# A change to a kernel

A Trainium2 kernel in raw Bass. Each change is traced through the code before it is run; then its result is given, and at the end why.

## The inputs

From the reference program:

~~~python
kernel_name = 'mk_vit_tower_d1_tok_img768_r4_075182'
~~~

The reference program's inputs, by name, type and shape:

~~~text
x: float32 [16, 3, 112, 112]
L0_tok_W_lin: float32 [192, 768]
L0_tok_b_lin: float32 [192]
L0_attn_Wqkv: float32 [576, 192]
L0_attn_Wp: float32 [192, 192]
L0_attn_bp: float32 [192]
L0_attn_w_q: float32 [12, 16]
L0_attn_w_k: float32 [12, 16]
L0_ffn_w_router: float32 [192, 8]
L0_ffn_wi: float32 [8, 192, 768]
L0_ffn_wo: float32 [8, 768, 192]
~~~

## The kernel

This version passes the check below. Parts that the changes do not touch are left out, as marked.

~~~python
from contextlib import ExitStack
import numpy as np
import concourse.bass as bass
from concourse import mybir
F32 = mybir.dt.float32
F32R = mybir.dt.float32r
BF16 = mybir.dt.bfloat16
ALU = mybir.AluOpType
ACT = mybir.ActivationFunctionType
AX = mybir.AxisListType
IMAGES, N_TOK, D = 16, 49, 192
PATCH = 768
KT = PATCH // 128
HEADS, HD = 12, 16
SCALE = float(HD) ** -0.5
EPS = 1e-5
E, F, CAP = 8, 768, 30
G, S = 8, 98
GH = G // 2
TH = GH * S
DA, DB = 128, 64
FT = F // 128
HS = GH * CAP
SLOTS = G * CAP
EC = E * CAP
NB = 12
B_COLS = 4 * N_TOK
A_COLS = 2 * B_COLS
QKV_J = DA + DB + DB + DB
QKV_W = 3 * QKV_J
SMALL = {}
def _place(name, width, at=[0]):
    SMALL[name] = (at[0], width)
    at[0] += width
# ... lines 35 to 41 left out
SMALL_FIRST = SMALL["wqk"][0] + SMALL["wqk"][1]
# ... lines 43 to 46 left out
_place("router_b", E)
_place("tri", S)
_place("ones", S)
_place("rank", GH * E)
_place("iota", CAP)
SMALL_W = sum(w for _, w in SMALL.values())
WO = F
WEXP = WO + FT * D
def build(nc, x_in, wtok_in, wqkv_in, small_in, wexp_in, wexp_b_in, out):
    ctx = ExitStack()
    with ctx:
        def sb(name, shape, dt=F32, scope=ctx):
            return scope.enter_context(nc.sbuf_tensor(name, shape, dt))
        def sem(name):
            return ctx.enter_context(nc.semaphore(name))
        ps = ctx.enter_context(nc.psum_tensor("ps", [128, 8, 512], F32))
        small = sb("small", [128, SMALL_W])
        def const(name, rows=128):
            at, w = SMALL[name]
            return small[0:rows, at:at + w]
        filler = sb("filler", [128, 512], BF16)
        tri = sb("tri", [S, S], BF16)
        ones = sb("ones", [S, S], BF16)
        blk = sb("blk", [128, 4, 128])
        h = sb("h", [S, G, D])
# ... lines 72 to 78 left out
        ACT_NORMS = (3, 4, 5)
# ... lines 80 to 110 left out
        def attention_tensors(half, names):
            return {n: sb(f"{n}{half}", [128, NB, N_TOK], F32, early) for n in names}
# ... lines 113 to 140 left out
        wqkv_loaded = sem("wqkv_loaded")
        tables_loaded = sem("tables_loaded")
        qkv_hi = sem("qkv_hi")
        qkv_lo = sem("qkv_lo")
        biased = sem("biased")
        cast_ready = sem("cast_ready")
        blk_ready = sem("blk_ready")
        tok_ready = sem("tok_ready")
# ... lines 149 to 160 left out
        proj_ready = {j: sem(f"{j}_ready") for j in "qkv"}
        proj_held = {j: sem(f"{j}_held") for j in "qkv"}
        att_logits = [sem(f"att_logits{a}") for a in (1, 2)]
        att_max = [sem(f"att_max{a}") for a in (1, 2)]
# ... lines 165 to 203 left out
        wo_loaded = [sem(f"wo_loaded{i}") for i in range(2)]
        wi_hi = sem("wi_hi")
        wi_lo = sem("wi_lo")
        wi_b_lo = sem("wi_b_lo")
        wo_hi = sem("wo_hi")
        wo_lo = sem("wo_lo")
        hid_psum = sem("hid_psum")
        hid_hi = sem("hid_hi")
# ... lines 212 to 218 left out
        block = ctx.enter_context(nc.Block())
        def blocks(bank):
            quads = ps[:, bank:bank + 2, :].rearrange("p b (h c) -> p (b h) c", h=2)[:, 0:NB // 4, 0:B_COLS]
            return quads.rearrange("p b (s n) -> p b s n", n=N_TOK)
        def a_blocks(bank):
            return ps[:, bank, :].rearrange("p (h c) -> p h c", h=2)[:, :, 0:B_COLS]
        def quads(t):
            return t.rearrange("p (b s) n -> p b s n", b=NB // 4)
        def spread(col):
            return col.rearrange("p (b s) -> p b s", b=NB // 4).unsqueeze(3).broadcast_to([128, NB // 4, 4, N_TOK])
        def normed(g, norm):
            p = norm * GH + g // 2
            by_act = [n in ACT_NORMS for n in range(p + 1)]
            return (xn_by_act, xn_by_dve)[not by_act[p]], 2 * (by_act.count(by_act[p]) - 1) + g % 2 + 1
        EMBED_BANK = 0
        TURN_BANK = 2
        PROJ_BANK = {"q": (4, 0), "k": (6, 6), "v": (4, 0)}
        LOGIT_BANK = ((2, 2), (6, 6))
        OUT_BANK = (4, 0)
        DISP_BANK = (4, 6, 2)
        Y_BANK = (6, 0)
        MIX_BANK = 2
        COMBT_BANK = (2, 6)
        COMB7T_BANK = 4
        def y_banks(e):
            bank = Y_BANK[e == E - 1]
            return ps[0:HS, bank:bank + 2, :]
        def dispatched(g, part):
            return ps[:, DISP_BANK[g % 3] + part, 0:2 * EC].rearrange("p (k e c) -> p k e c", k=2, e=E)
        def slots_of(t, g):
            return t[:, :, :, g * CAP:g * CAP + CAP]
        @block.sync
        def _(sp):
            half_k = KT // 2
            wtok_v = wtok_in.rearrange("p (k d) -> p k d", k=KT)
            x_v = x_in.rearrange("c p (k t) -> c p k t", k=KT)
            for k in (0, half_k):
                sp.dma_start(wtok[:, k:k + half_k, :], wtok_v[:, k:k + half_k, :]).then_inc(wtok_loaded[k // half_k], 16)
                sp.dma_start(x[:, 0, k:k + half_k], x_v[0, :, k:k + half_k]).then_inc(x_loaded[k // half_k], 16)
            sp.dma_start(small[:, 0:SMALL_FIRST], small_in[:, 0:SMALL_FIRST]).then_inc(small_loaded, 16)
            sp.dma_start(x[:, 1], x_v[1]).then_inc(x_loaded[2], 16)
            sp.dma_start(x[:, 2], x_v[2]).then_inc(x_loaded[3], 16)
            sp.dma_start(wqkv[:].rearrange("p k d -> p (k d)"), wqkv_in).then_inc(wqkv_loaded, 16)
            sp.dma_start(x[:, 3], x_v[3]).then_inc(x_loaded[4], 16)
            sp.dma_start(small[:, SMALL_FIRST:], small_in[:, SMALL_FIRST:]).then_inc(tables_loaded, 16)
            def load_in(e):
                sp.dma_start(raw[:, e % 2, 0:WO], wexp_in[e, :, 0:WO]).then_inc(wi_loaded[e % 2], 16)
                sp.dma_start(raw_b[:, e % 2, :], wexp_b_in[e]).then_inc(wi_loaded[e % 2], 16)
            def load_out(e):
                sp.dma_start(raw[:, e % 2, WO:WEXP], wexp_in[e, :, WO:WEXP]).then_inc(wo_loaded[e % 2], 16)
            def move_y(e):
                sp.wait_ge(y_held, e + 1)
                dst = y_all[CAP * (e % 4):CAP * (e % 4) + CAP, e // 4].rearrange("c (h g) d -> c h g d", h=2)
                for g in range(GH):
                    sp.dma_start(dst[:, :, g, :], y[g * CAP:g * CAP + CAP, e % 2]).then_inc(y_moved[e % 2], 16)
            for e in range(2):
                load_in(e)
                load_out(e)
            for e in range(2, E):
                sp.wait_ge(wi_hi, e - 1)
                sp.wait_ge(wi_lo, e - 1)
                sp.wait_ge(wi_b_lo, e - 1)
                load_in(e)
                sp.wait_ge(wo_hi, e - 1)
                sp.wait_ge(wo_lo, e - 1)
                load_out(e)
                if e >= 3:
                    move_y(e - 3)
            for e in range(E - 3, E - 1):
                move_y(e)
            for p in range(G // 2):
                sp.wait_ge(res_ready, p + 1)
                rows = out[2 * p * S:2 * (p + 1) * S, :].rearrange("(g s) d -> s g d", g=2)
                sp.dma_start(rows, res[:, 2 * p:2 * p + 2, :]).then_inc(stored, 16)
            sp.wait_ge(stored, 16 * (G // 2))
        @block.tensor
        def _(pe):
            def mm(o, a, b, first, last):
                return nc.tensor.matmul(o, a, b, start=first, stop=last)
            def mm3(o, a, b, first, last):
                mm(o, a[0], b[0], first, False)
                mm(o, a[0], b[1], False, False)
                return mm(o, a[1], b[0], False, last)
            def embed(g):
                if g > 0 and g % 2 == 0:
                    pe.wait_ge(x_loaded[g // 2 + 1], 16)
                if g >= 2:
                    pe.wait_ge(added, g - 1)
                for k in range(KT):
                    if g == 0 and k % (KT // 2) == 0:
                        pe.wait_ge(wtok_loaded[k // (KT // 2)], 16)
                        pe.wait_ge(x_loaded[k // (KT // 2)], 16)
                    last = mm(ps[0:S, EMBED_BANK + g % 2, 0:D], x[:, g // 2, k, (g % 2) * S:(g % 2) * S + S],
                              wtok[:, k, :], k == 0, k == KT - 1)
                last.then_inc(tok_ready, 1)
            def embed_parts(g):
                pe.wait_ge(x_part_lo, g // 2 - 1)
                pe.wait_ge(wtok_lo, 1)
                pe.wait_ge(added, g - 1)
                for k in range(KT):
                    last = mm3(ps[0:S, EMBED_BANK + g % 2, 0:D],
                               [p[:, g // 2 - 2, k, (g % 2) * S:(g % 2) * S + S] for p in x_part],
                               [p[:, k, :] for p in wtok_part], k == 0, k == KT - 1)
                last.then_inc(tok_ready, 1)
            def transposed(g, done):
                b = TURN_BANK + g % 2
                nc.tensor.transpose(ps[0:DA, b, 0:S], xn[:, g, 0:DA], const("ident", S)[:, 0:S])
                nc.tensor.transpose(ps[0:DB, b, 128:128 + S], xn[:, g, DA:D], const("ident", S)[:, 0:S]).then_inc(done, 1)
            def turn(g):
                pe.wait_ge(*normed(g, 0))
                if g in (4, 5):
                    pe.wait_ge(att_shift[0], 1)
                elif g >= 2:
                    pe.wait_ge(xnt_lo_ready, g - 1)
                transposed(g, tr_ready)
            def project(j, half):
                bank = PROJ_BANK[j][half]
                pe.wait_ge(xnt_lo_ready, GH * (half + 1))
                if (j, half) == ("q", 1):
                    pe.wait_ge(added, G)
                elif (j, half) == ("k", 1):
                    pe.wait_ge(att_shift[1], 1)
                elif j == "v":
                    pe.wait_ge(proj_held["q"], half + 1)
                n = "qkv".index(j)
                if half == 0:
                    pe.wait_ge(qkv_lo, 1 if j == "q" else 3)
                w0 = QKV_J * n
                t0 = TH * half
                def product(o, at, tokens, first, last):
                    hi, lo = (t[:, :, w0 + at:w0 + at + 128] for t in (wqkv_hi, wqkv_lo))
                    x_a, x_b = [t[:, tokens] for t in xnt_a], xnt_b[:, tokens]
                    mm3(o, (hi[:, 0, :], lo[:, 0, :]), x_a, first, False)
                    mm(o, hi[:, 1, :], x_b, False, False)
                    return mm(o, lo[:, 1, :], x_b, False, last)
                product(a_blocks(bank), 0, slice(t0, t0 + A_COLS), True, True)
                o = ps[:, bank + 1, 0:B_COLS]
                product(o, DA + DB, slice(t0, t0 + B_COLS), True, False)
                product(o, DA, slice(t0 + B_COLS, t0 + A_COLS), False, True).then_inc(proj_ready[j], 1)
            def logits(stage, half):
                bank = LOGIT_BANK[stage][half]
                if stage == 0:
                    pe.wait_ge(blk_ready, 4)
                    pe.wait_ge(xnt_lo_ready, GH * (half + 1))
                    pe.wait_ge(proj_held["q"], half + 1)
                    src = att[half]["q"]
                else:
                    pe.wait_ge(proj_held["k"], half + 1)
                    pe.wait_ge(kq_ready, half + 1)
                    src = att[half]["w"]
                src = src[:].rearrange("p s n -> p (s n)")
                mm(a_blocks(bank), blk[:, 2 * stage, :], src[:, 0:A_COLS], True, True)
                mm(ps[:, bank + 1, 0:B_COLS], blk[:, 2 * stage + 1, :], src[:, A_COLS:], True,
                   True).then_inc(att_logits[stage], 1)
            def fill(n, bank=7):
                for _ in range(n):
                    mm(ps[:, bank, :], filler[:, 0:128], filler[:], True, True)
            def acc(o, a, b, first, last):
                return nc.tensor.matmul(o, a, b, start=first, stop=last, skip_group_check=True)
            def out_operands(t, g):
                t = t[:].rearrange("p s n -> p (s n)")
                r, c = DB * (g // 2), A_COLS + g % 2 * S
                return t[:, g * S:g * S + S], t[r:r + DB, c:c + S], r
            def residual_q(half):
                bank = OUT_BANK[half]
                pe.wait_ge(proj_held["v"], half + 1)
                for g in range(GH):
                    q_a, q_b, r = out_operands(att[half]["q"], g)
                    o = ps[0:S, bank + g // 2, g % 2 * D:g % 2 * D + D]
                    acc(o[:, 0:DA], q_a, const("ident"), g % 2 == 0, False)
                    acc(o[:, DA:D], q_b, const("ident")[r:r + DB, r:r + DB], False, False)
            def attention_out(half):
                bank = OUT_BANK[half]
                pe.wait_ge(u_ready, half + 1)
                for g in range(GH):
                    o = ps[0:S, bank + g // 2, g % 2 * D:g % 2 * D + D]
                    u_a, u_b, r = out_operands(att[half]["w"], g)
                    acc(o, u_a, const("wp_a"), False, False)
                    last = acc(o, u_b, const("wp_b")[r:r + DB, :], False, g % 2 == 1)
                    if g % 2 == 1:
                        last.then_inc(attn_out, 1)
            def turn2(g):
                pe.wait_ge(*normed(g, 1))
                if g < 2:
                    pe.wait_ge(att_shift[0], 2)
                else:
                    pe.wait_ge(xn2t_ready, g - 1)
                transposed(g, tr2_ready)
            def router(p):
                for gg in (2 * p, 2 * p + 1):
                    pe.wait_ge(xn2t_ready, gg + 1)
                    at = gg % GH * E
                    o = ps[0:S, OUT_BANK[p // 2], at:at + E]
                    mm(o, xn2t_a[:, gg, :], const("router_a"), True, False)
                    last = mm(o, xn2t_b[:, gg, :], const("router_b", DB), False, True)
                last.then_inc(router_ready, 1)
            def cumulate(half):
                bank = OUT_BANK[half] + 1
                pe.wait_ge(first_ready, half + 1)
                mm(ps[0:S, bank, 0:GH * E], tri[:], chosen[:, half, 0, :], True, True)
                mm(ps[0:S, bank, GH * E:2 * GH * E], ones[:], chosen[:, half, 0, :], True, False)
                pe.wait_ge(choice_ready, half + 1)
                mm(ps[0:S, bank, GH * E:2 * GH * E], tri[:], chosen[:, half, 1, :], False, True).then_inc(cum_ready, 1)
            def dispatch(g):
                pe.wait_ge(x_lo_ready, g // 2 + 1)
# ... lines 424 to 436 left out
            def turn_comb(half):
# ... lines 438 to 441 left out
                for q in range(4):
                    g = GH * half + q
                    b = COMBT_BANK[half] + q // 2
                    for s in range(2):
                        c = (q % 2 * 2 + s) * 128
                        rows = (HS, HS - CAP)[s]
                        last = nc.tensor.transpose(ps[0:rows, b, c:c + S], comb[:, g, s * HS:s * HS + rows],
                                                   const("ident", S)[:, 0:S])
                last.then_inc(combT_psum, 1)
            def turn_comb7():
                pe.wait_ge(comb7_ready, 2)
                for g in range(G):
                    last = nc.tensor.transpose(ps[0:HS, COMB7T_BANK + g // GH, g % GH * 128:g % GH * 128 + S],
                                               comb7[:, g // GH, g % GH * HS:g % GH * HS + HS], const("ident", S)[:, 0:S])
                last.then_inc(comb7T_psum, 1)
            def expert_in(e, pairs=range(FT // 2)):
                pe.wait_ge(wi_hi, e + 1)
                pe.wait_ge(wi_lo, e + 1)
                pe.wait_ge(wi_b_lo, e + 1)
                buf = e % 2
                for pair in pairs:
                    for t in range(2):
                        f = 2 * pair + t
                        o = ps[:, 3 * buf + pair, t * SLOTS:t * SLOTS + SLOTS]
                        mm3(o, [w[buf][:, p, f * 128:f * 128 + 128] for p in range(2)], [p[:, 0, e, :] for p in ei], True, False)
                        mm(o, w_b[buf][:, f * 128:f * 128 + 128], ei[0][:, 1, e, :], False, False)
                        last = mm(o, w_b[buf][:, f * 128:f * 128 + 128], ei[1][:, 1, e, :], False, True)
                    last.then_inc(hid_psum, 1)
            def expert_out(e, buf):
                pe.wait_ge(wo_hi, e + 1)
                pe.wait_ge(wo_lo, e + 1)
                pe.wait_ge(hid_hi, 3 * (e + 1))
                pe.wait_ge(hid_lo, 3 * (e + 1))
                for half in range(2):
                    bank = ps[0:HS, Y_BANK[e == E - 1] + half, 0:2 * D]
                    for f in range(FT):
                        cols = slice(half * HS, half * HS + HS)
                        wo = w[buf][:, :, WO + f * D:WO + f * D + D]
                        acc(bank.rearrange("p (h d) -> p h d", h=2), h_hi[buf][:, f, cols], wo, f == 0, False)
                        last = acc(bank[:, 0:D], h_lo[buf][:, f, cols], wo[:, 0, :], False, f == FT - 1)
                last.then_inc(y_psum, 1)
            def mixed(g):
                return ps[0:S, MIX_BANK + g // 2, g % 2 * 256:g % 2 * 256 + D]
            pe.wait_ge(filler_ready, 1)
            fill(8)
            embed(0)
            embed(1)
            embed(2)
            embed(3)
            pe.wait_ge(small_loaded, 16)
            turn(0)
            turn(1)
            embed_parts(4)
            turn(2)
            turn(3)
            embed_parts(5)
            project("q", 0)
            project("k", 0)
            logits(0, 0)
            embed_parts(6)
            embed_parts(7)
            turn(4)
            turn(5)
            project("v", 0)
            turn(6)
            turn(7)
            logits(1, 0)
            residual_q(0)
            project("q", 1)
            project("k", 1)
            logits(0, 1)
            project("v", 1)
            pe.wait_ge(tables_loaded, 16)
            attention_out(0)
            residual_q(1)
            logits(1, 1)
            pe.wait_ge(att_shift[1], 2)
            fill(3)
            pe.wait_ge(att_exp[1], 2)
            fill(5)
            turn2(0)
            turn2(1)
            fill(2)
            attention_out(1)
            turn2(2)
            turn2(3)
            router(0)
            router(1)
            fill(4)
            turn2(4)
            turn2(5)
            turn2(6)
            turn2(7)
            router(2)
            router(3)
            fill(3)
            pe.wait_ge(cast_ready, 2)
            cumulate(0)
            fill(6, 7)
            dispatch(0)
            pe.wait_ge(route_shift, 2)
            fill(1, 0)
            dispatch(1)
            fill(3, 0)
            cumulate(1)
            fill(2, 0)
            dispatch(2)
            fill(1, 0)
            dispatch(3)
            dispatch(4)
            dispatch(5)
            dispatch(6)
            dispatch(7)
            turn_comb(0)
            pe.wait_ge(ei_hi_ready, G)
            pe.wait_ge(ei_lo_ready[0], GH)
            pe.wait_ge(ei_lo_ready[1], GH)
            expert_in(0, (0,))
            turn_comb7()
            expert_in(0, (1,))
            turn_comb(1)
            pe.wait_ge(combT_ready, 1)
# ... lines 564 to 592 left out
        def _(act):
            def copy_turned(g, ready, to_a, to_b, bank, done, count):
                act.wait_ge(ready, count)
                nc.scalar.activation(to_a, ps[0:DA, bank, 0:S], ACT.Copy)
                nc.scalar.activation(to_b, ps[0:DB, bank, 128:128 + S], ACT.Copy).then_inc(done, 1)
            def hold(j, half):
                bank = PROJ_BANK[j][half]
                act.wait_ge(proj_ready[j], half + 1)
                nc.scalar.activation(quads(att[half][j][:]), blocks(bank), ACT.Copy).then_inc(proj_held[j], 1)
            def att_exps(stage, half):
                act.wait_ge(att_shift[stage], half + 1)
                e = att[half]["e"]
                nc.scalar.activation(e[:], e[:], ACT.Exp).then_inc(att_exp[stage], 1)
            def turned1(g):
                bank, cols = TURN_BANK + g % 2, slice(g * S, g * S + S)
                act.wait_ge(tr_ready, g + 1)
                nc.scalar.activation(xnt_a[0][:, cols], ps[0:DA, bank, 0:S], ACT.Copy)
                nc.scalar.activation(xnt_b[0:DB, cols], ps[0:DB, bank, 128:128 + S], ACT.Copy).then_inc(xnt_hi_ready, 1)
            def split_wtok():
                for half_k in range(2):
                    act.wait_ge(wtok_loaded[half_k], 16)
                nc.scalar.activation(wtok_part[0][:], wtok[:], ACT.Copy).then_inc(wtok_hi, 1)
            def split_patches(c):
                act.wait_ge(x_loaded[c + 1], 16)
                nc.scalar.activation(x_part[0][:, c - 2], x[:, c], ACT.Copy).then_inc(x_part_hi, 1)
            def split_qkv(j):
                cols = slice(QKV_J * j, QKV_J * j + QKV_J)
                nc.scalar.activation(wqkv_hi[:, :, cols], wqkv[:, :, cols], ACT.Copy).then_inc(qkv_hi, 1)
            def turned2(g):
                copy_turned(g, tr2_ready, xn2t_a[:, g, :], xn2t_b[:, g, :], TURN_BANK + g % 2, xn2t_ready, g + 1)
            def norm_apply(p):
                act.wait_ge(ln_bias_ready, p - ACT_NORMS[0] + 1)
                for i in range(2):
                    g = 2 * (p % GH) + i
                    nc.scalar.activation(xn[:, g, :], h[:, g, :], ACT.Identity, bias=ln_bias[:, g:g + 1],
                                         scale=rstd[:, g:g + 1]).then_inc(xn_by_act, 1)
            def split_x(p):
                act.wait_ge(*normed(2 * p + 1, 1))
                gs = slice(2 * p, 2 * p + 2)
                nc.scalar.activation(x_hi[:, gs, 0:D], xn[:, gs, :], ACT.Copy)
                nc.scalar.activation(x_hi[:, gs, D:], xn[:, gs, DA:], ACT.Copy).then_inc(x_hi_ready, 1)
            def route_exps(half):
                act.wait_ge(route_shift, half + 1)
                gs = slice(GH * half, GH * half + GH)
                nc.scalar.activation(ex[:, gs, :], shifted[:, gs, :], ACT.Exp).then_inc(route_exp, 1)
            def slots_hi(g):
                act.wait_ge(ei_hi_psum, g + 1)
                nc.scalar.activation(slots_of(ei[0], g), dispatched(g, 0), ACT.Copy).then_inc(ei_hi_ready, 1)
            def slots_lo(g):
                act.wait_ge(ei_lo_psum, g + 1)
                nc.scalar.activation(slots_of(ei[1], g), dispatched(g, 1), ACT.Copy).then_inc(ei_lo_ready[0], 1)
            def split_in(e):
                act.wait_ge(wi_loaded[e % 2], 2 * 16 * (e // 2 + 1))
                if e >= 2:
                    act.wait_ge(hid_psum, 3 * (e - 1))
                nc.scalar.activation(w_b[e % 2][0:DB, :], raw_b[:, e % 2, :], ACT.Copy)
                nc.scalar.activation(w[e % 2][:, 0, 0:WO], raw[:, e % 2, 0:WO], ACT.Copy).then_inc(wi_hi, 1)
            def split_out(e):
                act.wait_ge(wo_loaded[e % 2], 16 * (e // 2 + 1))
                if e >= 2:
                    act.wait_ge(y_psum, e - 1)
                nc.scalar.activation(w[e % 2][:, 0, WO:WEXP], raw[:, e % 2, WO:WEXP], ACT.Copy).then_inc(wo_hi, 1)
            def hidden_hi(e, pairs=range(FT // 2)):
                for pair in pairs:
                    act.wait_ge(hid_psum, 3 * e + pair + 1)
                    if e >= 2 and pair == 0:
                        act.wait_ge(y_psum, e - 1)
                    nc.scalar.activation(h_hi[e % 2][:, 2 * pair:2 * pair + 2, :],
                                         ps[:, 3 * (e % 2) + pair, 0:2 * SLOTS].rearrange("p (t s) -> p t s", t=2),
                                         ACT.Relu).then_inc(hid_hi, 1)
            def turned_comb(half):
                act.wait_ge(combT_psum, half + 1)
                for s in range(2):
                    rows = (HS, HS - CAP)[s]
                    src = ps[0:rows, COMBT_BANK[half]:COMBT_BANK[half] + 2, :]
                    src = src.rearrange("p b (g e s) -> p b g e s", g=2, e=2)[:, :, :, s, 0:S]
                    dst = combT[0:rows, GH * half:GH * half + GH, s, :].rearrange("p (b g) s -> p b g s", b=2)
                    last = nc.scalar.activation(dst, src, ACT.Copy)
                last.then_inc(combT_ready, 1)
            def turned_comb7():
                act.wait_ge(comb7T_psum, 1)
                src = ps[0:HS, COMB7T_BANK:COMB7T_BANK + 2, :].rearrange("p b (g s) -> p b g s", g=GH)[:, :, :, 0:S]
                nc.scalar.activation(comb7T[:].rearrange("p (b g) s -> p b g s", b=2), src, ACT.Copy)\
                    .then_inc(comb7T_ready, 1)
            def low_y(e):
                act.wait_ge(y_psum, e + 1)
                if e >= 1:
                    act.wait_ge(y_held, e)
                nc.scalar.activation(y_low[:], y_banks(e)[:, :, D:2 * D], ACT.Copy).then_inc(y_low_held, 1)
            split_wtok()
            split_patches(2)
            act.wait_ge(wqkv_loaded, 16)
            for j in range(3):
                split_qkv(j)
            turned1(0)
            turned1(1)
            split_patches(3)
            turned1(2)
            turned1(3)
            hold("q", 0)
            hold("k", 0)
            att_exps(0, 0)
            turned1(4)
            turned1(5)
            norm_apply(3)
            hold("v", 0)
            turned1(6)
            turned1(7)
            split_in(0)
            att_exps(1, 0)
            split_out(0)
            hold("q", 1)
            hold("k", 1)
            att_exps(0, 1)
            hold("v", 1)
            split_in(1)
            att_exps(1, 1)
            norm_apply(4)
            turned2(0)
            turned2(1)
            split_x(0)
            norm_apply(5)
            split_x(1)
            turned2(2)
            turned2(3)
            turned2(4)
            turned2(5)
            route_exps(0)
            turned2(6)
            turned2(7)
            split_x(2)
            split_x(3)
            route_exps(1)
            for g in range(4):
                slots_hi(g)
                slots_lo(g)
            for g in range(4, 8):
                slots_hi(g)
            turned_comb(0)
            hidden_hi(0, (0,))
            turned_comb7()
            hidden_hi(0, (1,))
            turned_comb(1)
            hidden_hi(0, (2,))
            for e in range(E - 1):
                if e + 2 < E:
                    split_in(e + 2)
                hidden_hi(e + 1)
                split_out(e + 1)
                low_y(e)
            low_y(E - 1)
        @block.vector
        def _(dve):
            def norm_stats(p):
                g0 = 2 * (p % GH)
                for i in range(2):
                    (embedded, attended)[p // GH](g0 + i)
                for i in range(2):
                    dve.wait_ge(added, 2 * p + i + 1)
                    nc.vector.bn_stats(stats[:, g0 + i, :], h[:, g0 + i, :]).then_inc(ln_stats, 1)
                for i in range(2):
                    dve.wait_ge(ln_stats, 2 * p + i + 1)
                    nc.vector.bn_aggr(moments[:, g0 + i, :], stats[:, g0 + i, :]).then_inc(ln_moments, 1)
            def norm_apply(p):
                dve.wait_ge(ln_rstd, p + 1)
                for i in range(2):
                    g = 2 * (p % GH) + i
                    nc.vector.tensor_scalar(xn[:, g, :], h[:, g, :], moments[:, g, 0:1], rstd[:, g:g + 1],
                                            ALU.subtract, ALU.mult).then_inc(xn_by_dve, 1)
            def turned1(g):
                bank, cols = TURN_BANK + g % 2, slice(g * S, g * S + S)
                dve.wait_ge(xnt_hi_ready, g + 1)
                nc.vector.tensor_tensor(xnt_a[1][:, cols], ps[0:DA, bank, 0:S], xnt_a[0][:, cols].bitcast(F32), ALU.subtract)
                nc.vector.tensor_tensor(xnt_b[DB:128, cols], ps[0:DB, bank, 128:128 + S], xnt_b[0:DB, cols].bitcast(F32),
                                        ALU.subtract).then_inc(xnt_lo_ready, 1)
            def embedded(g):
                dve.wait_ge(tok_ready, g + 1)
                nc.vector.tensor_tensor(h[:, g, :], ps[0:S, EMBED_BANK + g % 2, 0:D], const("bias", S), ALU.add).then_inc(added, 1)
            def attended(g):
                dve.wait_ge(attn_out, g // 2 + 1)
                dve.wait_ge(biased, g // 2 + 1)
                bank = OUT_BANK[g // GH] + g % GH // 2
                nc.vector.tensor_tensor(h[:, g, :], ps[0:S, bank, g % 2 * D:g % 2 * D + D], h[:, g, :],
                                        ALU.add).then_inc(added, 1)
            def col(half, stage, n):
                return acol[:, half, stage, n, :]
            def softmax_shift(stage, half):
                lg, e = blocks(LOGIT_BANK[stage][half]), att[half]["e"]
                dve.wait_ge(att_logits[stage], half + 1)
                nc.vector.tensor_reduce(col(half, stage, 0).rearrange("p (b s) -> p b s", b=NB // 4), lg, AX.X,
                                        ALU.max).then_inc(att_max[stage], 1)
                dve.wait_ge(att_max[stage], half + 1)
                if stage == 1:
                    dve.wait_ge(att_weighted[0], half + 1)
                nc.vector.tensor_tensor(quads(e[:]), lg, spread(col(half, stage, 0)), ALU.subtract)\
                    .then_inc(att_shift[stage], 1)
            def softmax_sum(stage, half):
                dve.wait_ge(att_exp[stage], half + 1)
                nc.vector.tensor_reduce(col(half, stage, 1), att[half]["e"][:], AX.X, ALU.add).then_inc(att_sum[stage], 1)
                dve.wait_ge(att_sum[stage], half + 1)
                nc.vector.reciprocal(col(half, stage, 3), col(half, stage, 1)).then_inc(att_rsum[stage], 1)
            def softmax_mean(stage, half):
                dve.wait_ge(att_weighted[stage], half + 1)
                nc.vector.tensor_reduce(col(half, stage, 2), att[half]["w"][:], AX.X, ALU.add).then_inc(att_wsum[stage], 1)
                dve.wait_ge(att_wsum[stage], half + 1)
                dve.wait_ge(att_rsum[stage], half + 1)
                nc.vector.tensor_tensor(col(half, stage, 4), col(half, stage, 2), col(half, stage, 3), ALU.mult)\
                    .then_inc(att_glob[stage], 1)
                dve.wait_ge(att_glob[stage], half + 1)
                src, done = (("k", kq_ready), ("v", u_ready))[stage]
                dve.wait_ge(proj_held[src], half + 1)
                nc.vector.tensor_tensor(quads(att[half]["w"][:]), quads(att[half][src][:]),
                                        spread(col(half, stage, 4)), ALU.mult).then_inc(done, 1)
            steps = [0]
            def step(ins):
                steps[0] += 1
                ins.then_inc(route_step, 1)
                dve.wait_ge(route_step, steps[0])
            def per_group(c):
                return c.unsqueeze(2).broadcast_to([S, GH, E])
            def route_shifts(half):
                gs = slice(GH * half, GH * half + GH)
                lg = ps[0:S, OUT_BANK[half], 0:GH * E].rearrange("p (g e) -> p g e", g=GH)
                dve.wait_ge(router_ready, 2 * (half + 1))
                step(nc.vector.tensor_reduce(cols[:, half, 0, :], lg, AX.X, ALU.max))
                nc.vector.tensor_tensor(shifted[:, gs, :], lg, per_group(cols[:, half, 0, :]), ALU.subtract)\
                    .then_inc(route_shift, 1)
            def flat(t):
                return t.rearrange("p g e -> p (g e)")
            def route_first(half):
                gs = slice(GH * half, GH * half + GH)
                rank = const("rank", S)
                rank3 = rank.rearrange("p (g e) -> p g e", g=GH)
                first = chosen[:, half, 0, :].rearrange("p (g e) -> p g e", g=GH)
                dve.wait_ge(route_exp, half + 1)
                step(nc.vector.scalar_tensor_tensor(flat(ranked[:, gs, :]), flat(ex[:, gs, :]), 1.0, rank, ALU.is_ge, ALU.mult))
                step(nc.vector.tensor_reduce(cols[:, half, 3, :], ranked[:, gs, :], AX.X, ALU.max))
                nc.vector.tensor_tensor(first, rank3, per_group(cols[:, half, 3, :]), ALU.is_equal).then_inc(first_ready, 1)
                nc.vector.tensor_reduce(cols[:, half, 1, :], ex[:, gs, :], AX.X, ALU.add)
            def route_second(half):
                gs = slice(GH * half, GH * half + GH)
                rank3 = const("rank", S).rearrange("p (g e) -> p g e", g=GH)
                second = chosen[:, half, 1, :].rearrange("p (g e) -> p g e", g=GH)
                dve.wait_ge(first_ready, half + 1)
# ... lines 837 to 844 left out
            def route_slots(half):
                dve.wait_ge(choice_ready, half + 1)
                dve.wait_ge(cum_ready, half + 1)
                cum = ps[0:S, OUT_BANK[half] + 1, 0:2 * GH * E]
                nc.vector.tensor_tensor(slot2[:, half].rearrange("p c n -> p (c n)"), chosen[:, half].rearrange("p c n -> p (c n)"),
                                        cum, ALU.mult).then_inc(cum_used, 1)
                dve.wait_ge(cum_used, half + 1)
                nc.vector.tensor_tensor(slot[:, half, :], slot2[:, half, 0, :], slot2[:, half, 1, :], ALU.add).then_inc(slot_ready, 1)
            def one_hot(p):
                half, n = p // 2, 2 * E
                if p % 2 == 0:
                    dve.wait_ge(slot_ready, half + 1)
                at = p % 2 * n
                nc.vector.tensor_tensor(
                    disp[:, 2 * p:2 * p + 2, :].rearrange("p g (e c) -> p (g e) c", e=E),
                    slot[:, half, at:at + n].unsqueeze(2).broadcast_to([S, n, CAP]),
                    const("iota", S).unsqueeze(1).broadcast_to([S, n, CAP]), ALU.is_equal).then_inc(disp_ready, 1)
            def slots_lo(g):
                dve.wait_ge(ei_lo_psum, g + 1)
                nc.vector.tensor_copy(slots_of(ei[1], g), dispatched(g, 1)).then_inc(ei_lo_ready[1], 1)
            def hidden_lo(e):
                for pair in range(FT // 2):
                    dve.wait_ge(hid_hi, 3 * e + pair + 1)
                    if e >= 2 and pair == 0:
                        dve.wait_ge(y_psum, e - 1)
                    nc.vector.scalar_tensor_tensor(
                        h_lo[e % 2][:, 2 * pair:2 * pair + 2, :].rearrange("p t s -> p (t s)"),
                        ps[:, 3 * (e % 2) + pair, 0:2 * SLOTS], 0.0,
                        h_hi[e % 2][:, 2 * pair:2 * pair + 2, :].rearrange("p t s -> p (t s)").bitcast(F32),
                        ALU.max, ALU.subtract).then_inc(hid_lo, 1)
            def split_patches(c):
                dve.wait_ge(x_part_hi, c - 1)
                nc.vector.tensor_tensor(x_part[1][:, c - 2], x[:, c], x_part[0][:, c - 2].bitcast(F32),
                                        ALU.subtract).then_inc(x_part_lo, 1)
            def split_in_b(e):
                dve.wait_ge(wi_hi, e + 1)
                nc.vector.tensor_tensor(w_b[e % 2][DB:128, :], raw_b[:, e % 2, :], w_b[e % 2][0:DB, :].bitcast(F32),
                                        ALU.subtract).then_inc(wi_b_lo, 1)
            def hold_y(e):
                dve.wait_ge(y_low_held, e + 1)
                if e >= 2:
                    dve.wait_ge(y_moved[e % 2], 16 * GH * (e // 2))
                nc.vector.tensor_tensor(y[:, e % 2], y_banks(e)[:, :, 0:D], y_low[:], ALU.add).then_inc(y_held, 1)
            nc.vector.memset(filler[:], 1.0).then_inc(filler_ready, 1)
            dve.wait_ge(small_loaded, 16)
            at = SMALL["wqk"][0]
            for j in range(4):
                nc.vector.tensor_scalar(blk[:, j, :], const("mask"), small[:, at + j:at + j + 1], SCALE, ALU.mult,
                                        ALU.mult).then_inc(blk_ready, 1)
            norm_stats(0)
            split_patches(2)
            norm_apply(0)
            norm_stats(1)
            turned1(0)
            turned1(1)
            norm_apply(1)
            turned1(2)
            turned1(3)
            norm_stats(2)
            split_patches(3)
            norm_apply(2)
            softmax_shift(0, 0)
            softmax_sum(0, 0)
            norm_stats(3)
            turned1(4)
            turned1(5)
            softmax_mean(0, 0)
            turned1(6)
            turned1(7)
            softmax_shift(1, 0)
            split_in_b(0)
            softmax_sum(1, 0)
            softmax_mean(1, 0)
            softmax_shift(0, 1)
            softmax_sum(0, 1)
            softmax_mean(0, 1)
            norm_stats(4)
            softmax_shift(1, 1)
            norm_stats(5)
            softmax_sum(1, 1)
            softmax_mean(1, 1)
            dve.wait_ge(tables_loaded, 16)
            nc.vector.tensor_copy(tri[:], const("tri", S)).then_inc(cast_ready, 1)
            nc.vector.tensor_copy(ones[:], const("ones", S)).then_inc(cast_ready, 1)
            norm_stats(6)
            norm_stats(7)
            norm_apply(6)
            route_shifts(0)
            norm_apply(7)
            route_first(0)
            route_second(0)
            route_shifts(1)
            route_slots(0)
            one_hot(0)
            route_first(1)
            route_second(1)
            one_hot(1)
            route_slots(1)
            one_hot(2)
            one_hot(3)
            for g in range(4, 8):
                slots_lo(g)
            split_in_b(1)
            hidden_lo(0)
            for e in range(E):
                if e + 2 < E:
                    split_in_b(e + 2)
                if e + 1 < E:
                    hidden_lo(e + 1)
                hold_y(e)
            for p in range(4):
                dve.wait_ge(mix_psum, p + 1)
                nc.vector.tensor_tensor(res[:, 2 * p:2 * p + 2, :],
                                        ps[0:S, MIX_BANK + p, :].rearrange("p (g d) -> p g d", g=2)[:, :, 0:D],
                                        h[:, 2 * p:2 * p + 2, :], ALU.add).then_inc(res_ready, 1)
        @block.gpsimd
        def _(pool):
            def inverse_std(p):
                gs = slice(2 * (p % GH), 2 * (p % GH) + 2)
                pool.wait_ge(ln_moments, 2 * p + 2)
                nc.gpsimd.tensor_tensor(var[:, gs], moments[:, gs, 1], const("eps", S), ALU.add).then_inc(ln_var, 1)
                if p in ACT_NORMS:
                    nc.gpsimd.tensor_tensor(minus_mean[:, gs], moments[:, gs, 0], const("minus", S), ALU.mult).then_inc(ln_minus, 1)
                pool.wait_ge(ln_var, p + 1)
                nc.gpsimd.tensor_tensor(rstd[:, gs], var[:, gs], const("power", S), ALU.pow).then_inc(ln_rstd, 1)
                if p in ACT_NORMS:
                    pool.wait_ge(ln_minus, p - ACT_NORMS[0] + 1)
                    pool.wait_ge(ln_rstd, p + 1)
                    nc.gpsimd.tensor_tensor(ln_bias[:, gs], minus_mean[:, gs], rstd[:, gs], ALU.mult).then_inc(ln_bias_ready, 1)
            def weigh(stage, half):
                pool.wait_ge(att_exp[stage], half + 1)
                src = "qk"[stage]
                pool.wait_ge(proj_held[src], half + 1)
                if stage == 1:
                    pool.wait_ge(att_logits[1], half + 1)
                nc.gpsimd.tensor_tensor(att[half]["w"][:], att[half]["e"][:], att[half][src][:], ALU.mult)\
                    .then_inc(att_weighted[stage], 1)
            def split_qkv(j):
                cols = slice(QKV_J * j, QKV_J * j + QKV_J)
                pool.wait_ge(qkv_hi, j + 1)
                nc.gpsimd.tensor_tensor(wqkv_lo[:, :, cols], wqkv[:, :, cols], wqkv_hi[:, :, cols].bitcast(F32),
                                        ALU.subtract).then_inc(qkv_lo, 1)
            def bias(p):
                pool.wait_ge(*normed(2 * p + 1, 0))
                gs = slice(2 * p, 2 * p + 2)
                nc.gpsimd.tensor_tensor(h[:, gs, :], h[:, gs, :], const("bp", S).unsqueeze(1).broadcast_to([S, 2, D]),
                                        ALU.add).then_inc(biased, 1)
            def split(e, hi, done, a, b):
                pool.wait_ge(hi, e + 1)
                nc.gpsimd.tensor_tensor(w[e % 2][:, 1, a:b], raw[:, e % 2, a:b], w[e % 2][:, 0, a:b].bitcast(F32),
                                        ALU.subtract).then_inc(done, 1)
            def split_in(e):
                split(e, wi_hi, wi_lo, 0, WO)
            def split_out(e):
                split(e, wo_hi, wo_lo, WO, WEXP)
            def split_x(p):
                pool.wait_ge(x_hi_ready, p + 1)
                gs = slice(2 * p, 2 * p + 2)
                nc.gpsimd.tensor_tensor(x_lo[:, gs, 0:D], xn[:, gs, :], x_hi[:, gs, 0:D].bitcast(F32), ALU.subtract)
                nc.gpsimd.tensor_tensor(x_lo[:, gs, D:], xn[:, gs, DA:], x_hi[:, gs, D:].bitcast(F32), ALU.subtract)\
                    .then_inc(x_lo_ready, 1)
            def gates(half):
                gs = slice(GH * half, GH * half + GH)
                n = GH * E
                pool.wait_ge(rsum_ready, half + 1)
                pool.wait_ge(choice_ready, half + 1)
                nc.gpsimd.tensor_tensor(gate[:, half, 0, :], chosen[:, half, 0, :], chosen[:, half, 1, :], ALU.add)\
                    .then_inc(gate_step, 1)
                nc.gpsimd.tensor_tensor(gate[:, half, 1, :].rearrange("p (g e) -> p g e", g=GH), ex[:, gs, :],
                                        cols[:, half, 2, :].unsqueeze(2).broadcast_to([S, GH, E]), ALU.mult)\
                    .then_inc(gate_step, 1)
                pool.wait_ge(gate_step, 3 * half + 2)
                nc.gpsimd.tensor_tensor(gate[:, half, 2, :], gate[:, half, 0, :], gate[:, half, 1, :], ALU.mult)\
                    .then_inc(gate_step, 1)
                pool.wait_ge(gate_step, 3 * half + 3)
                pool.wait_ge(disp_ready, 2 * half + 2)
                nc.gpsimd.tensor_tensor(comb[:, gs, :].rearrange("p g (e c) -> p (g e) c", e=E),
                                        disp[:, gs, :].rearrange("p g (e c) -> p (g e) c", e=E).bitcast(F32),
                                        gate[:, half, 2, :].unsqueeze(2).broadcast_to([S, n, CAP]), ALU.mult)\
                    .then_inc(comb_ready, 1)
                own = comb7[:, half, :].rearrange("p (g n) -> p g n", g=GH)[:, :, 0:CAP]
                last_gate = gate[:, half, 2, :].rearrange("p (g e) -> p g e", g=GH)[:, :, E - 1:E]
                nc.gpsimd.tensor_tensor(own, disp[:, gs, EC - CAP:EC].bitcast(F32), last_gate.broadcast_to([S, GH, CAP]),
                                        ALU.mult).then_inc(comb7_ready, 1)
            nc.gpsimd.memset(comb7[:], 0.0).then_inc(comb7_zero, 1)
            pool.wait_ge(comb7_zero, 1)
            pool.wait_ge(small_loaded, 16)
            pool.wait_ge(wtok_hi, 1)
            nc.gpsimd.tensor_tensor(wtok_part[1][:], wtok[:], wtok_part[0][:].bitcast(F32), ALU.subtract).then_inc(wtok_lo, 1)
            inverse_std(0)
            split_qkv(0)
            inverse_std(1)
            split_qkv(1)
            split_qkv(2)
            inverse_std(2)
            pool.wait_ge(tables_loaded, 16)
            bias(0)
            bias(1)
            weigh(0, 0)
            inverse_std(3)
            bias(2)
            weigh(1, 0)
            bias(3)
            split_in(0)
            weigh(0, 1)
            split_out(0)
            inverse_std(4)
            weigh(1, 1)
            inverse_std(5)
            split_x(0)
            inverse_std(6)
            inverse_std(7)
            split_x(1)
            split_in(1)
            split_x(2)
            split_x(3)
            gates(0)
            gates(1)
            for e in range(E - 1):
                if e + 2 < E:
                    split_in(e + 2)
                split_out(e + 1)
def kernel(**inputs):
    import concourse.bacc as _bacc
    from concourse.bass_utils import run_bass_kernel_spmd as _run
    a = {k: np.asarray(v) for k, v in inputs.items()}
    f32 = np.float32
    xi = a["x"].reshape(IMAGES, 3, 7, 16, 7, 16).transpose(3, 5, 1, 0, 2, 4).reshape(KT, 128, 4, 2 * S)
    xi = np.ascontiguousarray(xi.transpose(2, 1, 0, 3)).reshape(4, 128, KT * 2 * S)
    wt = np.ascontiguousarray(a["L0_tok_W_lin"].T.reshape(KT, 128, D).transpose(1, 0, 2)).reshape(128, KT * D)
    wq = a["L0_attn_Wqkv"].T
    wqkv = np.zeros((128, 2, QKV_W), f32)
    for k, rows in enumerate((slice(0, DA), slice(DA, D))):
        n = rows.stop - rows.start
        for j in range(3):
            at = QKV_J * j
            wqkv[:n, k, at:at + DA] = wq[rows, D * j:D * j + DA]
            wqkv[:n, k, at + DA + DB:at + DA + 2 * DB] = wq[rows, D * j + DA:D * j + D]
    wqkv[DB:, 1] = wqkv[:DB, 1]
    small = np.zeros((128, SMALL_W), f32)
    def put(name, value):
        at, w = SMALL[name]
        value = np.asarray(value)
        small[:value.shape[0], at:at + w] = value
    put("bias", np.broadcast_to(a["L0_tok_b_lin"], (128, D)))
    head = np.arange(128) // HD
    put("bp", np.broadcast_to(a["L0_attn_bp"], (128, D)))
    put("mask", (head[:, None] == head[None, :]).astype(f32))
    wqv, wkv = a["L0_attn_w_q"].reshape(D), a["L0_attn_w_k"].reshape(D)
    put("wqk", np.stack([wqv[:DA], np.tile(wqv[DA:], 2), wkv[:DA], np.tile(wkv[DA:], 2)], axis=1))
    put("ident", np.eye(128, dtype=f32))
# ... lines 1096 to 1099 left out
    put("router_b", a["L0_ffn_w_router"][DA:])
    put("tri", np.triu(np.ones((S, S), f32)))
    put("ones", np.ones((S, S), f32))
    put("rank", np.broadcast_to(np.tile(E - np.arange(E, dtype=f32), GH), (S, GH * E)))
    put("iota", np.broadcast_to(np.arange(1, CAP + 1, dtype=f32), (S, CAP)))
# ... lines 1105 to 1115 left out
    args = [nc.dram_tensor(k, v.shape, F32, kind="ExternalInput").ap() for k, v in arrays.items()]
    out = nc.dram_tensor("out_0_dram", (IMAGES * N_TOK, D), F32, kind="ExternalOutput").ap()
# ... lines 1118 to 1121 left out
~~~

## The check

Each version is built for the chip and then run in the instruction-level simulator with its race detector on. The run must end, and the outputs must be finite and agree with the reference within bounds. A version can fail by a data race, a semaphore race, a deadlock, NaN or inf, wrong values, a read of memory that it has not written, or a refusal by the build. The simulator fills memory that was never written with NaN and refuses most reads of bytes that still belong to an earlier tile. The race detector takes semaphore waits and drains, with what follows from them, as order. Queue order serves between TensorE's matmuls and transposes, except in the row-tile case below; on another engine it does not order a compute instruction's write after an earlier compute instruction's read, whatever the distance. It also counts as data races, when nothing orders them, two engines on one PSUM bank and 32-partition quadrant, reads included; two matmuls from different row tiles of one tiling mode into one bank and quadrant; and two Pool instructions in which different Q7 cores both read or both write the same 16 partitions, the cores being counted from each operand's start partition. A wait on an engine's compute instruction covers its earlier compute instructions. Most reads of SBUF or PSUM bytes last written under another tensor's name are refused, padding included.

## Change 1, to the kernel above

~~~diff
--- before.py
+++ after.py
@@ -262,29 +262,31 @@
             sp.dma_start(x[:, 3], x_v[3]).then_inc(x_loaded[4], 16)
             sp.dma_start(small[:, SMALL_FIRST:], small_in[:, SMALL_FIRST:]).then_inc(tables_loaded, 16)
             def load_in(e):
+                if e >= 2:
+                    sp.wait_ge(wi_hi, e - 1)
+                    sp.wait_ge(wi_lo, e - 1)
+                    sp.wait_ge(wi_b_lo, e - 1)
                 sp.dma_start(raw[:, e % 2, 0:WO], wexp_in[e, :, 0:WO]).then_inc(wi_loaded[e % 2], 16)
                 sp.dma_start(raw_b[:, e % 2, :], wexp_b_in[e]).then_inc(wi_loaded[e % 2], 16)
             def load_out(e):
+                if e >= 2:
+                    sp.wait_ge(wo_hi, e - 1)
+                    sp.wait_ge(wo_lo, e - 1)
                 sp.dma_start(raw[:, e % 2, WO:WEXP], wexp_in[e, :, WO:WEXP]).then_inc(wo_loaded[e % 2], 16)
             def move_y(e):
                 sp.wait_ge(y_held, e + 1)
                 dst = y_all[CAP * (e % 4):CAP * (e % 4) + CAP, e // 4].rearrange("c (h g) d -> c h g d", h=2)
                 for g in range(GH):
                     sp.dma_start(dst[:, :, g, :], y[g * CAP:g * CAP + CAP, e % 2]).then_inc(y_moved[e % 2], 16)
-            for e in range(2):
+            for e in range(3):
                 load_in(e)
                 load_out(e)
-            for e in range(2, E):
-                sp.wait_ge(wi_hi, e - 1)
-                sp.wait_ge(wi_lo, e - 1)
-                sp.wait_ge(wi_b_lo, e - 1)
-                load_in(e)
-                sp.wait_ge(wo_hi, e - 1)
-                sp.wait_ge(wo_lo, e - 1)
-                load_out(e)
-                if e >= 3:
-                    move_y(e - 3)
-            for e in range(E - 3, E - 1):
+            load_in(3)
+            for e in range(E - 1):
+                if e + 4 < E:
+                    load_in(e + 4)
+                if e + 3 < E:
+                    load_out(e + 3)
                 move_y(e)
             for p in range(G // 2):
                 sp.wait_ge(res_ready, p + 1)
@@ -503,18 +505,21 @@
             turn(4)
             turn(5)
             project("v", 0)
+            pe.wait_ge(proj_held["k"], 1)
+            fill(5)
             turn(6)
             turn(7)
+            fill(2)
             logits(1, 0)
-            residual_q(0)
             project("q", 1)
             project("k", 1)
             logits(0, 1)
             project("v", 1)
+            residual_q(0)
             pe.wait_ge(tables_loaded, 16)
             attention_out(0)
+            logits(1, 1)
             residual_q(1)
-            logits(1, 1)
             pe.wait_ge(att_shift[1], 2)
             fill(3)
             pe.wait_ge(att_exp[1], 2)
@@ -689,6 +694,7 @@
             split_patches(3)
             turned1(2)
             turned1(3)
+            split_in(0)
             hold("q", 0)
             hold("k", 0)
             att_exps(0, 0)
@@ -698,7 +704,6 @@
             hold("v", 0)
             turned1(6)
             turned1(7)
-            split_in(0)
             att_exps(1, 0)
             split_out(0)
             hold("q", 1)
@@ -900,19 +905,19 @@
             norm_apply(1)
             turned1(2)
             turned1(3)
+            split_patches(3)
             norm_stats(2)
-            split_patches(3)
             norm_apply(2)
+            split_in_b(0)
             softmax_shift(0, 0)
+            norm_stats(3)
             softmax_sum(0, 0)
-            norm_stats(3)
             turned1(4)
             turned1(5)
             softmax_mean(0, 0)
             turned1(6)
             turned1(7)
             softmax_shift(1, 0)
-            split_in_b(0)
             softmax_sum(1, 0)
             softmax_mean(1, 0)
             softmax_shift(0, 1)
~~~

### Trace

1. The diff, hunk by hunk.
 - SP: the waits move into `load_in` and `load_out`. The order becomes in/out 0, 1, 2, then in 3, then seven trips of `load_in(e + 4)`, `load_out(e + 3)`, `move_y(e)`. It touches `raw`, `raw_b`, `wi_loaded`, `wo_loaded`, `y_all` and `y_moved`.
 - PE: after `project("v", 0)` come `pe.wait_ge(proj_held["k"], 1)` and `fill(5)`; `fill(2)` precedes `logits(1, 0)` (bank 7). `residual_q(0)` moves behind `project("v", 1)` (banks 4, 5). `logits(1, 1)` (banks 6, 7) now precedes `residual_q(1)` (banks 0, 1).
 - ACT: `split_in(0)` moves from after `turned1(7)` to before `hold("q", 0)` (`w[0]`, `w_b[0]`, `wi_hi`).
 - DVE: `split_patches(3)` goes before `norm_stats(2)`, `split_in_b(0)` before `softmax_shift(0, 0)`, and `norm_stats(3)` before `softmax_sum(0, 0)`.

2. SP, overwriting of `raw`. Does any load lose its waits? For e >= 2, `load_in(e)` carries `wi_hi`, `wi_lo` and `wi_b_lo` at e-1, and `load_out(e)` carries `wo_hi` and `wo_lo` at e-1. These are the removed waits, value for value. `load_in(4)` rewrites slot 0, whose last readers are expert 2's splits, counted by the value 3. Closed.

3. SP, semaphore counts. `wi_loaded[0]` is waited for at 32, 64, 96, 128. `load_in(4)` is issued only after `wi_hi` 3, which follows ACT's wait for 64, so its increments cannot help meet the 64. `load_in(3)` needs `wi_hi` 2, which follows the wait for 32 on `wi_loaded[1]`. The `wo_loaded` increments are spaced the same way. For `y_moved[0]`, `move_y(2)` waits for `y_held` 3, and `hold_y(2)` waits for 64 before that. The in-flight mixing of two DMAs on one semaphore that the Trainium skill's DMA page warns of is therefore excluded between generations.

4. SP, deadlock. Trip e=0 of the new loop:
 - `load_in(4)` needs `wi_hi` 3, from ACT's first loop trip, `split_in(2)`. That needs `wi_loaded[0]` 64 (`load_in(2)`, already issued) and `hid_psum` 3.
 - `wi_b_lo` 3 comes from `split_in_b(2)`, first in DVE's loop; `wi_lo` 3 comes from Pool's first trip.
 - `load_out(3)` needs `wo_hi` 2 and `wo_lo` 2, from `split_out(1)`, whose data is loaded.
 - `move_y(0)` needs `y_held` 1.
 None needs a later SP instruction. ACT's next trip needs `load_in(3)` and `load_out(2)`, both already issued.

5. A middle trip, e=2. `load_in(6)` needs `wi_hi` 5, from `split_in(4)`, loaded by `load_in(4)`. `load_out(5)` needs `wo_hi` 4, from `split_out(3)`, loaded by `load_out(3)` at e=0. `move_y(2)` needs `hold_y(2)`, which waits for `y_moved[0]` 64 from `move_y(0)`. At e=3, `load_in(7)` needs `split_in(5)`, loaded at e=1, and `move_y(3)` needs `y_moved[1]` 64 from `move_y(1)`.

6. The last trips. At e=4, `load_out(7)` needs `split_out(5)`, loaded at e=2. At e=5 and e=6 there are only moves. `hold_y(6)` waits for `y_moved[0]` 192 (moves 0, 2, 4) and `hold_y(7)` for `y_moved[1]` 192 (moves 1, 3, 5). All eight experts load and seven y blocks move, as before. No cycle appears.

7. Could `y_all` be written too early? The old `move_y(0)` followed wi waits at 2 and wo waits at 2; the new one follows wi at 3 and wo at 2. `move_y(1)` followed 3 and 3, and now follows 4 and 3. The new waits are never weaker.

8. PE fills, bank 7. `project("k", 0)` wrote banks 6 and 7, which `hold("k", 0)` reads. Does `fill(5)` collide with that read? `proj_held["k"]` at 1 is incremented by that very ACT instruction, and the wait stands before the fill. Until `logits(1, 0)` no other engine touches bank 7; `project("v", 0)` uses 4 and 5, the turns 2 and 3. `logits(1, 0)` restarts the bank on the same PE queue, where matmuls complete in program order by the Trainium skill's TensorE page. `filler` spans 128 rows, so no new row tile arises.

9. Can the added wait hang? ACT reaches `hold("k", 0)` after `turned1(3)`, `split_in(0)` (only a DMA) and `hold("q", 0)`. PE has issued both projections by then. It does not hang.

10. `residual_q(0)` later. Between `project("v", 0)` and it, PE writes banks 7, 2/3, 7, 6/7, 0/1, 6/7, 2/3 and 0/1; none of these writes touches 4 or 5. Its wait on `proj_held["v"]` moves with it. Do the crossed instructions lean on that wait? `project("q", 1)` waits for `added` 8, `project("k", 1)` for `att_shift[1]` 1, `logits(0, 1)` for `xnt_lo_ready` 8, and `project("v", 1)` for `proj_held["q"]` 2. Each covers its own banks. The source `att[0]["q"]` and the half-1 tensors are separate names, all allocated in `early`, so `hold("q", 1)` does not overwrite it. The start and accumulate pairs in banks 4 and 5 stay uninterrupted until `attention_out(0)`.

11. `logits(1, 1)` earlier. It waits for `proj_held["k"]` 2 and `kq_ready` 2; banks 6 and 7 are then drained. DVE reaches `kq_ready` 2 in `softmax_mean(0, 1)`, before `norm_stats(4)`. `residual_q(1)` waits for `proj_held["v"]` 2, and ACT gets there without it. `softmax_mean(1, 1)` carries its own `proj_held["v"]` wait, so nothing transitive is lost. The row-64 pieces of `attention_out(0)` go to bank 5 and those of `residual_q(1)` to bank 1, so rows 0 and 64 still do not meet.

12. ACT `split_in(0)`. It waits for `wi_loaded[0]` 32, so `raw` and `raw_b` have landed. Old ACT order put it after `tr_ready` 8, hence after `embed_parts(7)`; now only `tr_ready` 4 precedes it. Could `w` or `w_b` share bytes with `x_part` or `wtok_part`? The allocation lines are left out. `w[0]` was already written while `att`, `wqkv_hi` and `wqkv_lo` were in use, so it must be apart from those; nothing printed puts it over the patch tensors. This stays the residual doubt.

13. DVE order.
 - `split_patches(3)` needs `x_part_hi` 2, which ACT gives before `turned1(2)`.
 - `norm_stats(2)` needs `tok_ready` 5 and 6, from `embed_parts(4)` and `(5)`, which need `x_part_lo` 1.
 - `split_in_b(0)` needs `wi_hi` 1, given after ACT's `turned1(3)`; DVE's `turned1(3)` lies ahead of it. `turn(4)` needs `att_shift[0]` 1, which follows, and no loop closes.
 - `norm_stats(3)` needs `embed_parts(6)` and `(7)`, which follow `logits(0, 0)` and need `added` 5 and 6 only.

14. `softmax_sum(0, 0)` later. `weigh(0, 0)` waits for `att_exp[0]`, not for the sum, so Pool reaches `inverse_std(3)`. `softmax_shift(1, 0)` rewrites `e` only after `att_sum` and `att_weighted[0]`. `split_in_b(0)` writes rows 64 to 127 of `w_b[0]` from operands starting at partition 0, as before. Closed.

15. Weighing. No printed line gives a fault. The riskiest new PSUM access is `fill(5)` on bank 7, closed by `pe.wait_ge(proj_held["k"], 1)`; the unseen placement of `w` is what remains. The forecast is that the version passes.

Verdict before the run: it passes the check (chance of passing: 85 in 100).

### Result

The version passed the check.

## Why change 1 passed

A near version failed with a data race:

~~~text
PsumBankConflict: PSUM bank conflict (core 0): DVE READ(ps) and the earlier PE WRITE(ps) both use PSUM bank 7, partitions 0-31, and nothing orders them: the earlier instruction is PE instruction #201 and engine DVE is only synchronized with PE instructions through #182.
Prior Instruction I-413 :  PE Matmult out=[dt.float32@ps_set+3584:[[4096, 128], [1, 512]]] in=[dt.bfloat16@filler_set:[[512, 128], [1, 512]], dt.bfloat16@filler_set:[[512, 128], [1, 128]]] start_tensor_calc=True stop_tensor_calc=True tile_size=(128, 128) tile_position=(0, 0) 
[cut]
~~~

From that version to this one (the hunks that bear on the fault; 6 others are left out):

~~~diff
--- before.py
+++ after.py
@@ -508,11 +510,11 @@
             turn(6)
             turn(7)
-            residual_q(0)
+            fill(2)
             logits(1, 0)
             project("q", 1)
-            fill(4)
+            project("k", 1)
             logits(0, 1)
-            project("k", 1)
             project("v", 1)
+            residual_q(0)
             pe.wait_ge(tables_loaded, 16)
             attention_out(0)
~~~

The easiest place to break is bank 7, the default of `fill`, because `logits(1, 0)` writes banks 6 and 7 and `softmax_shift(1, 0)` reads them on DVE.

In the passing version `fill(5)` stands behind `pe.wait_ge(proj_held["k"], 1)`, so ACT's read in `hold("k", 0)` is over. `fill(2)` precedes `logits(1, 0)`, whose `att_logits[1]` increment DVE awaits. The next PE write to bank 7 is `project("k", 1)`, behind `pe.wait_ge(att_shift[1], 1)`, which DVE increments on its last read of those banks.

The near version issued `fill(4)` after `project("q", 1)` and before `project("k", 1)`. Its guards, `xnt_lo_ready` and `added`, say nothing of `softmax_shift(1, 0)`. The message names a PE filler matmul on bank 7 and a DVE read, with DVE synchronized through #182 and the fill at #201. That gap of 19 fits 15 matmuls of `project("q", 1)` plus four fills, if only matmuls count. The DVE instruction is cut off, so `softmax_shift(1, 0)` is likely.

The deciding rule is the check's: two engines on one bank and quadrant need order, reads included. The Trainium skill's PSUM page reports the same collision on trn2 hardware.

The trace in hindsight. The forecast was right. Steps 8 and 10 decided it: the fills stand before `logits(1, 0)`, and `project("k", 1)` waits for `att_shift[1]` 1 before reusing bank 7.

Step 13 is false in saying that `embed_parts(6)` and `(7)` "need `added` 5 and 6 only". They also wait for `x_part_lo` 2 (`g // 2 - 1`) and `wtok_lo` 1. No loop follows, since `split_patches(3)` now precedes `norm_stats(2)` on DVE.

Step 12 rested on left-out allocation lines. The pass settles, for this checker, that the earlier write of `w[0]` and `w_b[0]` meets no live bytes of the patch tensors. It also settles the deadlock questions of steps 4 to 6.

To carry over. When filler matmuls or projections move around a PSUM bank that another engine reads, check for each such read, earlier products in the bank included, that each new PE write to that bank stands either before the matmuls whose result is read or behind a wait that covers the read.
